# A change to a kernel

A Trainium2 kernel in raw Bass. Each change is traced through the code before it is run; then its result is given, and at the end why.

## The inputs

From the reference program:

~~~python
kernel_name = 'mk_adj_preln_d1_adj_512_c38185'
_drawn_inputs = setup_inputs
def setup_inputs(seed: int = 0):
    np.random.seed(seed)
    _w = jnp.asarray
    def _rec_inputs():
        import jax
        import jax.numpy as jnp
        _gk = jax.random.key(seed)
        x = -0.0005963 + 1.001 * jax.random.normal(jax.random.fold_in(_gk, 1), (6144, 512), jnp.float32)
        _w = (1.0 + jnp.arange(6144, dtype=jnp.float32)) ** -0.5
        _w = _w / _w.mean()
        _pij = jnp.clip(0.000651042 * _w[:, None] * _w[None, :], 0.0, 1.0)
        _a = jax.random.uniform(jax.random.fold_in(_gk, 2), (6144, 6144)) < _pij
        adj = _a.astype(jnp.int32)
        return x, adj
    x, adj = _rec_inputs()
    def _L0_gnn_setup():
        import jax, jax.numpy as jnp
        import numpy as np
        N = 6144
        IN_FEATS = 512
        OUT_FEATS = 64
        NHEADS = 8
        ALPHA = 0.2
        NEG_BIG = -9000000000000000.0
        key = jax.random.key(seed)
        k_x, k_adj, k_w, k_a1, k_a2 = jax.random.split(key, 5)
        x = jax.random.normal(k_x, (N, IN_FEATS), dtype=jnp.float32)
        adj = jax.random.randint(k_adj, (N, N), 0, 2, dtype=jnp.int32)
        gain = 1.414
        bw = gain * np.sqrt(6.0 / (IN_FEATS + OUT_FEATS))
        W = jax.random.uniform(k_w, (NHEADS, IN_FEATS, OUT_FEATS), jnp.float32, -bw, bw)
        ba = gain * np.sqrt(6.0 / (OUT_FEATS + 1))
        a1 = jax.random.uniform(k_a1, (NHEADS, OUT_FEATS), jnp.float32, -ba, ba)
        a2 = jax.random.uniform(k_a2, (NHEADS, OUT_FEATS), jnp.float32, -ba, ba)
        return {'x': x, 'adj': adj, 'W': W, 'a1': a1, 'a2': a2}
    _L0_gnn_all = _L0_gnn_setup()
    _L0_gnn_in = {k: v for k, v in _L0_gnn_all.items() if k in ('W', 'a1', 'a2', )}
    del _L0_gnn_all
    return {
        "x": x,
        "adj": adj,
        "L0_gnn_W": _L0_gnn_in["W"],
        "L0_gnn_a1": _L0_gnn_in["a1"],
        "L0_gnn_a2": _L0_gnn_in["a2"],
    }
def setup_inputs(seed=0):
    import zlib
    import numpy as np
    out = dict(_drawn_inputs(seed))
    spreads = {}
    factors = {}
    for name, (base, spread) in spreads.items():
        noise = np.random.default_rng([zlib.crc32(name.encode()), seed]).standard_normal(out[name].shape)
        drawn = base * np.exp(spread * noise) if base else spread * noise
        out[name] = jnp.asarray(drawn.astype(out[name].dtype))
    for name, factor in factors.items():
        out[name] = (out[name] * factor).astype(out[name].dtype)
    return out
~~~

## The kernel

This version passes the check below. Parts that the changes do not touch are left out, as marked.

~~~python
import concourse.bass as bass
from concourse import mybir
from contextlib import ExitStack
F32 = mybir.dt.float32
BF16 = mybir.dt.bfloat16
I32 = mybir.dt.int32
ALU = mybir.AluOpType
ACT = mybir.ActivationFunctionType
AX = mybir.AxisListType
P = 128
N = 6144
D = 512
H = 8
F = 64
HF = H * F
TILES = N // P
KC = D // P
TABLE = HF + H
# ... lines 19 to 24 left out
GROUP = 1024
GROUPS = N // GROUP
XB = 6
EARLY = 30
HALF = N // 2
PACK = 4
def cuts(shares, inside=(), narrowest=8):
    marks = {0, N} | set(range(0, N, 512)) | set(inside)
    marks |= {narrowest * round(N * (k / shares) ** 2 / narrowest) for k in range(1, shares)}
    marks = sorted(marks)
    kept = [0]
    for m in marks[1:]:
        if m - kept[-1] >= narrowest:
            kept.append(m)
    return list(zip(kept[:-1], kept[1:]))
def even_shares(shares):
    marks = [max(8 * PACK * (k > 0), N * k * k // (shares * shares)) for k in range(shares + 1)]
    return list(zip(marks[:-1], marks[1:]))
class Visit:
    def __init__(self, tile, lo, hi, segments, slots, blocks, kind, place, first, last):
# ... lines 45 to 47 left out
        self.kind, self.place, self.first, self.last = kind, place, first, last
# ... lines 49 to 53 left out
def make_visits():
# ... lines 55 to 57 left out
    for k in range(8):
        visits.append(Visit(0, eighths[k], eighths[k + 1], fine, 40, (1, 3), "A", k, k == 0, k == 7))
    half = even_shares(16)
    for k, (lo, hi) in enumerate(((0, 1536), (1536, N))):
        visits.append(Visit(1, lo, hi, half, 24, (4, 3), "B", k, k == 0, k == 1))
    middle = even_shares(8)
    for t in range(2, 12):
        visits.append(Visit(t, 0, N, middle, 24, edge_blocks(t), "B", t, True, True))
    wide = even_shares(4)
    for t in range(12, TILES):
        visits.append(Visit(t, 0, N, wide, 16, edge_blocks(t), "C", t - 12, True, True))
# ... lines 69 to 74 left out
SEGMENTS = max(len(v.segments) for v in VISITS)
# ... lines 76 to 78 left out
class Unit:
    def __init__(self, parts, group):
        v = VISITS[parts[0]]
        self.parts, self.group, self.tile, self.kind, self.slots = parts, group, v.tile, v.kind, v.slots
        self.direct, self.rest, self.first, self.last = v.direct, v.rest, v.first, v.last
        self.n = len(parts)
        self.tiles = len({VISITS[k].tile for k in parts})
        self.last = VISITS[parts[-1]].last
        self.directs, self.rests = self.n * v.direct, self.n * v.rest
        self.blocks = self.directs + self.rests
def make_units():
    units, v, group = [], 0, 0
    while v < len(VISITS):
# ... lines 92 to 94 left out
        whole = a.first and a.last and b.first and b.last
        n = 2 if alike and b is not a and (whole or a.tile == b.tile) else 1
        units.append(Unit(list(range(v, v + n)), group))
        group += units[-1].last
        v += n
    return units
UNITS = make_units()
U = len(UNITS)
GROUPED = [u for u in UNITS if u.last]
BLOCKS = max(u.blocks for u in UNITS)
RESTS = max(u.rests for u in UNITS)
# ... lines 106 to 120 left out
def segments_of(t):
    return [(lo // PACK, hi // PACK) for lo, hi in LAYOUTS[layout_of(t)]]
def buffer_of(i):
    return i % 6 if i < 2 * EARLY else (i - 2 * EARLY) % 3
# ... lines 125 to 139 left out
def pack(nc, act, sb, t, half):
# ... lines 141 to 147 left out
    nc.scalar.activation(words.bitcast(mybir.dt.uint8), sb["adj_rows"][buffer_of(i)][:], ACT.Square, bias=sb["eight"][:], scale=-17.0,
                         accum_out=sb["sums"][:, t, half:half + 1]).then_inc(sb["checked"], 1)
def greatest(nc, dve, sb, t, n):
    lo, hi = segments_of(t)[n]
# ... lines 152 to 155 left out
    if n == len(segments_of(t)) - 1:
        ins.then_inc(sb["best_found"], 1)
def search(nc, dve, sb, t, n):
    lo, hi = segments_of(t)[n]
# ... lines 160 to 163 left out
    if n == len(segments_of(t)) - 1:
# ... lines 165 to 189 left out
def fall(nc, dve, sb, t):
# ... lines 191 to 193 left out
    for v, first, segments in shares_of(t):
        places = sb["places"][:, t % 2, 8 * first:8 * (first + segments)].unsqueeze(1).to_broadcast([P, PACK, 8 * segments])
        ins = nc.vector.scalar_tensor_tensor(by_byte(sb["falling"], first, segments), places, -float(PACK),
                                             by_byte(sb["bases"][layout_of(t)], first, segments), ALU.mult, ALU.add)
# ... lines 198 to 207 left out
def scan_step(nc, dve, sb, t, n, first):
    segments = len(segments_of(t))
# ... lines 210 to 226 left out
def spread_over(costs, rounds):
    whole, done, rounds_of = sum(costs), 0.0, []
    for c in costs:
        rounds_of.append(min(rounds - 1, int((done + c / 2) / whole * rounds)))
        done += c
    return rounds_of
def scan_cost(t, n):
    segments = segments_of(t)
    lo, hi = segments[n % len(segments)]
    return 0.3 + 0.00107 * (hi - lo)
def setup(nc, sb, x, adj, W, a1, a2):
    with ExitStack() as ctx:
# ... lines 239 to 244 left out
        def _(sp):
            sp.dma_start(sb["x_rows"][:, 0], x[0:P]).then_inc(sb["x_loaded"][0], 16)
# ... lines 247 to 251 left out
            for u in range(1, 3):
                sp.dma_start(sb["x_rows"][:, u], x[u * P:(u + 1) * P]).then_inc(sb["x_loaded"][u], 16)
            load_adj(sp, sb, adj, 0)
            load_adj(sp, sb, adj, 1)
            for u in range(3, XB):
                sp.dma_start(sb["x_rows"][:, u], x[u * P:(u + 1) * P]).then_inc(sb["x_loaded"][u], 16)
# ... lines 258 to 265 left out
            nc.gpsimd.iota(sb["digits"][:], [[-1, N]], base=N + 1, channel_multiplier=0, allow_small_or_imprecise_dtypes=True)
            for t, segments in LAYOUTS.items():
                for _, first, count in shares_of(t):
                    for b in range(PACK):
                        for s in range(count):
                            nc.gpsimd.memset(by_byte(sb["bases"][t], first, count)[:, b, 8 * s:8 * s + 8], float(N + 1 - b - segments[first + s][0]))
            nc.gpsimd.memset(sb["eight"][:], 8.0)
        @block.vector
        def _(dve):
            def fold(kc):
                dve.wait_ge(product_done, kc + 1)
                nc.vector.tensor_reduce(sb["Wa"][:, kc, :], product[:, kc % 2].rearrange("p a h f -> p (a h) f"),
                                        AX.X, ALU.add).then_inc(folded, 1)
            dve.wait_ge(a_loaded, 32)
            for kc in range(KC):
                dve.wait_ge(w_loaded, 16 * KC)
                if kc >= 2:
                    dve.wait_ge(folded, kc - 1)
                nc.vector.tensor_tensor(product[:, kc % 2], sb["W"][:, kc, :].rearrange("p (h f) -> p h f", h=H)
                                        .unsqueeze(1).to_broadcast([P, 2, H, F]), a_rows[:], ALU.mult).then_inc(product_done, 1)
                if kc >= 1:
                    fold(kc - 1)
            fold(KC - 1)
def project_and_scan(nc, sb, x, adj, table):
# ... lines 290 to 297 stand in the diff
    scanned_in = {t: r[-1] for t, r in rounds_of.items()}
    act_items = [(t, half) for t in range(EARLY) for half in range(2)]
    act_round = [max(0, rounds_of[t][0] - 1) for t, half in act_items]
    assert all(act_round[2 * t] >= scanned_in[t - 2] for t in range(2, EARLY))
    with ExitStack() as ctx:
        def buf(name, shape, dtype=F32):
            return ctx.enter_context(nc.sbuf_tensor(name, shape, dtype))
        def psum(name, shape):
            return ctx.enter_context(nc.psum_tensor(name, shape, F32))
        def sem(name):
            return ctx.enter_context(nc.semaphore(name))
        stats = buf("stats", [P, TILES, 6])
        both, gap = buf("both", [P, TILES, 3]), buf("gap", [P, TILES, 3])
        weight_of_gap, minus_half, eps = buf("weight_of_gap", [P, 1]), buf("minus_half", [P, 1]), buf("eps", [P, 1])
        squares, std, rstd, scaled, shift = (buf(n, [P, TILES]) for n in ("squares", "std", "rstd", "scaled", "shift"))
        normed, normedT, h_rows = buf("normed", [P, 2, D]), buf("normedT", [P, 2, KC, P]), buf("h_rows", [P, HB, TABLE])
        keys = buf("keys", [P, N])
        crowd = buf("crowd", [P, 2, SEGMENTS * 8])
        found = buf("found", [P, 2, SLOTS["A"]])
        psT, psH, psS = psum("psT", [P, 2, KC, P]), psum("psH", [P, 2, HF]), psum("psS", [P, 2, 512])
        stored = [sem(f"stored{u}") for u in range(HB)]
        stats_done, moment_step, squares_done, std_done = sem("stats_done"), sem("moment_step"), sem("squares_done"), sem("std_done")
        rstd_done, scaled_done, shift_done, norm_done = sem("rstd_done"), sem("scaled_done"), sem("shift_done"), sem("norm_done")
        transposed, normedT_done, projected = sem("transposed"), sem("normedT_done"), sem("projected")
        h_copied, added, consts_set = sem("h_copied"), sem("added"), sem("consts_set")
        segments_done, crowd_step, crowd_done = sem("segments_done"), sem("crowd_step"), sem("crowd_done")
        block = ctx.enter_context(nc.Block())
        @block.sync
        def _(sp):
            for t in range(TILES):
                if t >= 1:
                    sp.wait_ge(h_copied, t)
                    sp.dma_start(table[(t - 1) * P:t * P], h_rows[:, (t - 1) % HB]).then_inc(stored[(t - 1) % HB], 16)
                if t + XB < TILES:
                    sp.wait_ge(norm_done, t + 1)
                    sp.dma_start(x_rows[:, t % XB], x[(t + XB) * P:(t + XB + 1) * P]).then_inc(x_loaded[t % XB], 16)
                for i in range(6, 2 * EARLY + 3):
# ... lines 335 to 337 left out
            sp.dma_start(table[(TILES - 1) * P:TILES * P], h_rows[:, (TILES - 1) % HB]).then_inc(stored[(TILES - 1) % HB], 16)
            for u in range(HB):
                sp.wait_ge(stored[u], 16 * (TILES // HB))
        @block.vector
        def _(dve):
            def moments(t):
                if t < TILES:
                    dve.wait_ge(x_loaded[t % XB], 16 * (t // XB + 1))
                    nc.vector.bn_stats(stats[:, t], x_rows[:, t % XB]).then_inc(stats_done, 1)
            def scale(t):
# ... lines 348 to 350 left out
            def key(g):
# ... lines 352 to 354 left out
                ins = nc.vector.scalar_tensor_tensor(keys[:, cols], sb["adj_rows"][half][:, g * GROUP - half * HALF:(g + 1) * GROUP - half * HALF],
                                                     float(STEP), sb["digits"][:, cols], ALU.mult, ALU.add)
                if g == GROUPS - 1:
                    ins.then_inc(sb["keyed"], 1)
            searches = [(which, j, lo, hi) for which, v in enumerate(shares) for j, (lo, hi) in enumerate(v.segments)]
            ends = [sum(len(v.segments) for v in shares[:which + 1]) for which in range(len(shares))]
            cuts_before = [sum(2 * (v.slots // 8) - 1 for v in shares[:which]) for which in range(len(shares))]
            def longest(n):
                which, j, lo, hi = searches[n]
                dve.wait_ge(sb["keyed"], 1)
                nc.vector.max(crowd[:, which % 2, 8 * j:8 * j + 8], keys[:, lo:hi]).then_inc(segments_done, 1)
            def crowded(which):
                v, u, cut = shares[which], which % 2, cuts_before[which]
# ... lines 368 to 372 left out
                begin, end = ends[which], ends[min(which + 1, len(shares) - 1)]
                for n in range(steps):
# ... lines 375 to 377 left out
                    if n % 2 == 0:
                        nc.vector.max(best, crowd[:, u, 0:width]).then_inc(crowd_step, 1)
                    else:
                        nc.vector.match_replace(crowd[:, u, 0:width], best, crowd[:, u, 0:width], -1.0).then_inc(crowd_step, 1)
# ... lines 382 to 385 left out
                nc.vector.tensor_scalar(sb["info" + v.kind][:, v.place, 0:v.slots], found[:, u, 0:v.slots],
                                        -float(STEP), 0.0, ALU.add, ALU.max).then_inc(crowd_done, 1)
# ... lines 388 to 390 left out
            scale(0)
            scale(1)
            for t in range(TILES):
                moments(t + 3)
                scale(t + 2)
                for (kind, what, _), r in zip(dve_items, dve_round):
                    if r != t:
                        continue
                    if kind == "key":
                        key(what)
                    elif kind == "crowd":
# ... lines 402 to 404 left out
            rank_last(nc, dve, sb, EARLY - 1)
        @block.scalar
        def _(act):
            def deviation(t):
                if t < TILES:
                    act.wait_ge(squares_done, t + 1)
                    nc.scalar.activation(std[:, t:t + 1], squares[:, t:t + 1], ACT.Sqrt, bias=eps[:], scale=1.0 / D).then_inc(std_done, 1)
            def norm(t):
                if t < TILES:
# ... lines 414 to 416 left out
                    nc.scalar.activation(normed[:, t % 2], x_rows[:, t % XB], ACT.Relu, bias=shift[:, t:t + 1],
                                         scale=rstd[:, t:t + 1]).then_inc(norm_done, 1)
# ... lines 419 to 423 left out
            def h_out(t):
                act.wait_ge(projected, t + 1)
                if t >= HB:
                    act.wait_ge(stored[t % HB], 16 * (t // HB))
                    act.wait_ge(added, t - HB + 1)
                nc.scalar.activation(h_rows[:, t % HB, 0:HF], psH[:, t % 2], ACT.Copy)
                nc.scalar.activation(sb["s12"][:, :, t], psS[:, t % 2, 0:2 * H].rearrange("p (a h) -> p a h", a=2), ACT.Copy)
                nc.scalar.activation(h_rows[:, t % HB, HF:TABLE], psS[:, t % 2, H:2 * H], ACT.Copy).then_inc(h_copied, 1)
# ... lines 432 to 472 left out
        def _(pool):
# ... lines 474 to 478 left out
            def spread(t):
# ... lines 480 to 482 left out
                nc.gpsimd.tensor_tensor(both[:, t], stats[:, t, 0:3], stats[:, t, 3:6], ALU.add).then_inc(moment_step, 1)
# ... lines 484 to 489 left out
                nc.gpsimd.tensor_tensor(squares[:, t:t + 1], both[:, t, 2:3], gap[:, t, 2:3], ALU.add).then_inc(squares_done, 1)
# ... lines 491 to 497 left out
            def add_up(t):
# ... lines 499 to 501 left out
                nc.gpsimd.tensor_tensor(sb["node_sum"][:], sb["node_sum"][:], h_rows[:, t % HB, 0:HF], ALU.add).then_inc(added, 1)
# ... lines 503 to 512 left out
def plan(nc, sb, table):
    first_late = next(k for k, v in enumerate(VISITS) if v.tile >= EARLY)
    E, C = first_late, first_late - FIRST["C"]
    kinds = (("A", 0, 8), ("B", 8, 20), ("C", 20, E))
    with ExitStack() as ctx:
        def buf(name, shape, dtype=F32):
            return ctx.enter_context(nc.sbuf_tensor(name, shape, dtype))
        def sem(name):
            return ctx.enter_context(nc.semaphore(name))
        used = {kind: buf("used" + kind, [P, v1 - v0, SLOTS[kind]]) for kind, v0, v1 in kinds}
        degree, half = buf("degree", [P, E]), buf("half", [P, E])
        listed, empty = buf("listed", [P, E]), buf("empty", [P, E])
        falling = buf("falling_col", [P, E, DIRECT])
        in_slots, in_rows = buf("in_slots", [P, EARLY]), buf("in_rows", [P, EARLY])
        most, hi_lo, ext = buf("most", [P, 2 * H]), buf("hi_lo", [H, 2]), buf("ext", [H, 2 * H])
        bound8, spread = buf("bound8", [P, 2 * H]), buf("spread", [P, H])
        raw, bound, flags = buf("raw", [P, TILES, H]), sb["bound"], sb["flags"]
        mean_row = buf("mean_row", [1, 2, TABLE])
# ... lines 531 to 534 left out
        made, step, summed, stored = sem("made"), sem("step"), sem("summed"), sem("mean_stored")
        degrees_ready, extremes_ready = sem("degrees_ready"), sem("extremes_ready")
        mean_ready, filled = sem("mean_ready"), sem("filled")
# ... lines 538 to 550 left out
        def _(dve):
# ... lines 552 to 561 left out
            did(nc.vector.tensor_reduce(in_rows[:], sb["sums"][:, 0:EARLY], AX.X, ALU.add))
            settle()
            for kind, v0, v1 in kinds:
                did(nc.vector.tensor_reduce(degree[:, v0:v1], used[kind][:], AX.X, ALU.add))
# ... lines 566 to 568 left out
            did(nc.vector.tensor_reduce(in_slots[:, 0:1], degree[:, 0:8], AX.X, ALU.add))
            did(nc.vector.tensor_reduce(in_slots[:, 1:2], degree[:, 8:10], AX.X, ALU.add))
            did(nc.vector.tensor_copy(in_slots[:, 2:EARLY], degree[:, 10:E]))
# ... lines 572 to 575 left out
            for v0, v1 in runs(0, E, lambda v: (v.kind, v.direct)):
                w = VISITS[v0]
                did(nc.vector.tensor_scalar(falling[:, v0:v1, 0:w.direct], sb["info" + w.kind][:, w.place:w.place + v1 - v0, 0:w.direct],
                                            -1.0, float(N + 1), ALU.mult, ALU.add))
            did(nc.vector.tensor_scalar(empty[:, 0:1], in_slots[:, 0:1], 0.0, None, ALU.is_equal))
            did(nc.vector.tensor_scalar(empty[:, 8:9], in_slots[:, 1:2], 0.0, None, ALU.is_equal))
            did(nc.vector.tensor_scalar(empty[:, 10:E], in_slots[:, 2:EARLY], 0.0, None, ALU.is_equal))
# ... lines 583 to 598 left out
            did(nc.vector.scalar_tensor_tensor(sb["neg_centre"][:, 0:E], psA[:, 0:E], 1.0, half[:], ALU.mult, ALU.add))
            settle()
            did(nc.vector.tensor_scalar(sb["neg_centre"][:, 0:E], sb["neg_centre"][:, 0:E], -1.0, 0.5, ALU.mult, ALU.add))
# ... lines 602 to 604 left out
            did(nc.vector.tensor_tensor(raw[:], S1(sb), bound8[:, 0:H].unsqueeze(1).to_broadcast([P, TILES, H]), ALU.add))
# ... lines 606 to 616 left out
            for kind, c in (("A", 8), ("B", 12), ("C", COUNT["C"])):
                info, s = sb["info" + kind], SLOTS[kind]
                did(nc.vector.tensor_copy(info[:, :, s + 1:s + 2], sb["row_no"][:].unsqueeze(2).to_broadcast([P, c, 1])))
                shares = {"A": [(0, 8, 0, 1)], "B": [(0, 2, 1, 1), (2, 12, 2, 10)], "C": [(0, 36, 12, 36)]}[kind]
                for p0, p1, t0, nt in shares:
# ... lines 622 to 626 left out
            did(nc.vector.tensor_scalar(in_rows[:], in_rows[:], -64.0 * N, None, ALU.add))
            settle()
            did(nc.vector.scalar_tensor_tensor(flags[:, 0:EARLY], in_slots[:], 17.0, in_rows[:], ALU.mult, ALU.not_equal))
# ... lines 630 to 633 left out
            did(nc.vector.tensor_scalar(mean_row[:, 0, 0:HF], psC[0:1, 0:HF], 1.0 / N, None, ALU.mult))
            did(nc.vector.tensor_copy(mean_row[:, 0, HF:TABLE], bound8[0:1, 0:H]))
            did(nc.vector.memset(mean_row[:, 1, HF:TABLE], NEG_BIG))
# ... lines 637 to 639 left out
        def _(pe):
# ... lines 641 to 648 left out
            nc.tensor.matmul(psC[:, 0:HF], sb["ones"][:], sb["node_sum"][:], start=True, stop=True).then_inc(summed, 1)
        @block.sync
        def _(sp):
            sp.wait_ge(mean_ready, 1)
            sp.dma_start(table[N:N + 2].rearrange("(o r) d -> o r d", o=1), mean_row[:]).then_inc(stored, 16)
            sp.wait_ge(stored, 16)
def attend_edges(nc, sb, x, adj, table, out):
    AHEAD, TURNS, RING = 3, 4, 36
    late = next(u for u, w in enumerate(UNITS) if w.tile >= EARLY)
    COUNTED = late - 6
    dve_items = [(t, n) for t in range(EARLY, TILES) for n in range(2 * len(segments_of(t)))]
    dve_round = spread_over([scan_cost(*item) for item in dve_items], COUNTED)
    rounds_of = {t: [r for (s, _), r in zip(dve_items, dve_round) if s == t] for t in range(EARLY, TILES)}
    scanned_in = {t: r[-1] for t, r in rounds_of.items()}
    act_items = [(t, half) for t in range(EARLY, TILES) for half in range(2)]
    act_round = [rounds_of[t][0] - 1 for t, half in act_items]
    E = next(k for k, v in enumerate(VISITS) if v.tile >= EARLY)
    LV, E0 = V - E, E - FIRST["C"]
    def ring(size):
        at, places, olds = 0, [], []
        for u, w in enumerate(UNITS):
            at = at if at + w.blocks <= size else 0
            old = [k for k in range(u) if places[k] < at + w.blocks and at < places[k] + UNITS[k].blocks]
            places.append(at)
            olds.append(max(old, default=-1))
            at += w.blocks
        return places, olds
    node_at, node_old = ring(RING)
    with ExitStack() as ctx:
        def buf(name, shape, dtype=F32):
            return ctx.enter_context(nc.sbuf_tensor(name, shape, dtype))
        def psum(name, shape):
            return ctx.enter_context(nc.psum_tensor(name, shape, F32))
        def sem(name):
            return ctx.enter_context(nc.semaphore(name))
        longest = max(u.rest for u in UNITS)
        edge_no, list_no = buf("edge_no", [P, longest * P]), buf("list_no", [P, longest])
        owner = buf("owner", [P, 2, RESTS * P])
        facts = buf("facts", [P, AHEAD, max(w.rests * (w.slots + INFO) for w in UNITS)])
        slot, key = buf("slot", [P, RESTS]), buf("key", [P, RESTS])
        chosen = buf("chosen", [P, RESTS * 40])
        column = buf("list_column", [P, AHEAD, RESTS], mybir.dt.uint32)
        nodes = buf("nodes", [P, RING, TABLE])
# ... lines 692 to 711 stand in the diff
        block = ctx.enter_context(nc.Block())
        xt = x.rearrange("(t p) d -> p t d", p=P)
        ot = out.rearrange("(t p) d -> p t d", p=P)
        owned = [sum(w.n for w in UNITS[:u]) for u in range(U + 1)]
        def landed(u):
            return 16 * sum(w.blocks for w in UNITS[u % AHEAD:u + 1:AHEAD])
        def looked(array, w):
            width = w.slots + INFO
            return array[:, 0:w.rests * width].rearrange("p (q c) -> p q c", c=width)
        def by_head(ap):
            return ap.rearrange("p q (h f) -> p q h f", h=H)
        def by_part(ap, w):
            return ap.rearrange("p (a k) h -> p a k h", a=w.n)
        def of_parts(src, w):
            if w.tiles < w.n:
                return src[:, w.tile:w.tile + 1].unsqueeze(2).to_broadcast([P, w.n, w.direct, H])
            return src[:, w.tile:w.tile + w.n].unsqueeze(2).to_broadcast([P, w.n, w.direct, H])
        def group_of(g):
            w = GROUPED[g]
            return w, UNITS.index(w)
        @block.gpsimd
        def _(pool):
            nc.gpsimd.iota(edge_no[:], [[1, longest * P]], base=0, channel_multiplier=0, allow_small_or_imprecise_dtypes=True).then_inc(made, 1)
            nc.gpsimd.iota(list_no[:], [[P, longest]], base=0, channel_multiplier=1, allow_small_or_imprecise_dtypes=True).then_inc(made, 1)
            nc.gpsimd.memset(falling[:], float(N + 1)).then_inc(late_cleared, 1)
# ... lines 737 to 744 stand in the diff
                    pool.wait_ge(shifted, 2 * (u - AHEAD) + 2)
                if node_old[u] >= 0:
                    pool.wait_ge(summed, node_old[u] + 1)
                if u == late:
                    pool.wait_ge(late_planned, 1)
                for i, v in enumerate(w.parts):
                    for j in range(w.direct):
                        nc.gpsimd.indirect_dma_start(out=nodes[:, node_at[u] + i * w.direct + j], out_offset=None, in_=table,
                                                     in_offset=bass.IndirectOffsetOnAxis(ap=sb["column"][:, v, j:j + 1], axis=0)
                                                     ).then_inc(gathered[k], 16)
                pool.wait_ge(columns, u + 1)
                for q in range(w.rests):
                    nc.gpsimd.indirect_dma_start(out=nodes[:, node_at[u] + w.directs + q], out_offset=None, in_=table,
                                                 in_offset=bass.IndirectOffsetOnAxis(ap=column[:, k, q:q + 1], axis=0)
                                                 ).then_inc(gathered[k], 16)
                if u >= 4 and UNITS[u - 4].last:
                    add_x(UNITS[u - 4].group)
            for u in range(U - 4, U):
# ... lines 763 to 782 stand in the diff
            for k in range(2):
                sp.wait_ge(stored[k], 16 * ((len(GROUPED) + 1 - k) // 2))
        @block.scalar
        def _(act):
            def square(u):
                if u >= U:
                    return
                w = UNITS[u]
                if u == late:
                    act.wait_ge(late_planned, 1)
                if u >= 2:
                    act.wait_ge(looked_up, u - 1)
                for i, v in enumerate(w.parts):
                    nc.scalar.activation(owner[:, u % 2, i * w.rest * P:(i + 1) * w.rest * P], edge_no[:, 0:w.rest * P], ACT.Square,
                                         bias=sb["neg_centre"][:, v:v + 1]).then_inc(squared, 1)
            def facts_out(u):
                if u >= U:
                    return
                w = UNITS[u]
                act.wait_ge(looked_up, u + 1)
                if u >= AHEAD:
                    act.wait_ge(shifted, 2 * (u - AHEAD) + 2)
                nc.scalar.activation(looked(facts[:, u % AHEAD], w), looked(psC, w), ACT.Copy).then_inc(facts_done, 1)
            def grow(g):
                w, o = GROUPED[g], g % 2
                act.wait_ge(agg_done, g + 1)
                if g >= 2:
                    act.wait_ge(stored[o], 16 * (g // 2))
                nc.scalar.activation(result[:, o, 0:w.tiles], agg[:, o, 0:w.tiles], ACT.Relu, scale=-1.0).then_inc(below_done, 1)
                act.wait_ge(below_done, g + 1)
                nc.scalar.activation(result[:, o, 0:w.tiles], result[:, o, 0:w.tiles], ACT.Exp, scale=-1.0).then_inc(grown_done, 1)
            act.wait_ge(made, 1)
            square(0)
            square(1)
            facts_out(0)
            square(2)
            facts_out(1)
            square(3)
            facts_out(2)
            for item, r in zip(act_items, act_round):
                if r < 0:
                    pack(nc, act, sb, *item)
            for u, w in enumerate(UNITS):
                due = [item for item, r in zip(act_items, act_round) if r == u]
                act.wait_ge(shifted, 2 * u + 2)
                if u >= 2:
                    act.wait_ge(summed, u - 1)
                nc.scalar.activation(psW[:, 0:w.blocks], score[:, 2, 0:w.blocks], ACT.Exp).then_inc(weights, 1)
                nc.scalar.activation(weight[:, u % 2, 0:w.blocks], score[:, 2, 0:w.blocks], ACT.Exp).then_inc(weights_kept, 1)
                facts_out(u + 3)
                square(u + 4)
                for item in due[:1]:
                    pack(nc, act, sb, *item)
                if u >= 1 and UNITS[u - 1].last:
                    grow(UNITS[u - 1].group)
                for item in due[1:]:
                    pack(nc, act, sb, *item)
            grow(UNITS[U - 1].group)
        @block.vector
        def _(dve):
            dve.wait_ge(made, 2)
            def own(u):
                if u >= U:
                    return
                w = UNITS[u]
# ... lines 848 to 852 left out
            def front(u):
                if u >= U:
                    return
                w = UNITS[u]
# ... lines 857 to 869 left out
                nc.vector.tensor_reduce(key[:, 0:q], pick, AX.X, ALU.add).then_inc(front_step, 1)
# ... lines 871 to 873 left out
                nc.vector.tensor_scalar(column[:, u % AHEAD, 0:q], key[:, 0:q], -1.0, float(N + 1), ALU.mult, ALU.add).then_inc(columns, 1)
            def turn(u):
                if u >= U:
                    return
                w = UNITS[u]
# ... lines 879 to 885 left out
            def score_edges(u):
                w = UNITS[u]
# ... lines 888 to 890 left out
                nc.vector.tensor_tensor(by_part(score[:, 0, 0:d], w), by_part(nodes[:, n0:n0 + d, HF:TABLE], w), of_parts(S1(sb), w),
                                        ALU.add).then_inc(added_s, 1)
                nc.vector.tensor_tensor(score[:, 0, d:b], nodes[:, n0 + d:n0 + b, HF:TABLE], rows[:, :, s + 2:s + 2 + H],
                                        ALU.add).then_inc(added_s, 1)
# ... lines 895 to 897 left out
                dve.wait_ge(leaky, u + 1)
                if u >= 1:
                    dve.wait_ge(weights_kept, u)
                nc.vector.tensor_tensor(by_part(score[:, 2, 0:d], w), by_part(score[:, 1, 0:d], w), of_parts(sb["bound"], w),
                                        ALU.subtract).then_inc(shifted, 1)
                nc.vector.tensor_tensor(score[:, 2, d:b], score[:, 1, d:b], rows[:, :, s + 2 + H:s + INFO],
                                        ALU.subtract).then_inc(shifted, 1)
            def weigh(u):
                w = UNITS[u]
                n0 = node_at[u]
                dve.wait_ge(weights, u + 1)
                for lo, hi in ((0, w.directs), (w.directs, w.blocks)):
                    rows = by_head(nodes[:, n0 + lo:n0 + hi, 0:HF])
                    nc.vector.tensor_tensor(rows, rows, psW[:, lo:hi].unsqueeze(3).to_broadcast([P, hi - lo, H, F]),
                                            ALU.mult).then_inc(weighted, 1)
            def normalise(g):
                w, u = group_of(g)
                o = g % 2
                dve.wait_ge(summed, u + 1)
                nc.vector.reciprocal(recip[:, 0:w.tiles * H], psD[:, o, 0:w.tiles * H]).then_inc(recips, 1)
                dve.wait_ge(recips, g + 1)
                if g >= 2:
                    dve.wait_ge(bent, g - 1)
                nc.vector.tensor_tensor(by_head(agg[:, o, 0:w.tiles]), by_head(psO[:, o, 0:w.tiles]),
                                        recip[:, 0:w.tiles * H].rearrange("p (a h) -> p a h", h=H).unsqueeze(3)
                                        .to_broadcast([P, w.tiles, H, F]), ALU.mult).then_inc(agg_done, 1)
            def finish(g):
                w, o = GROUPED[g], g % 2
                dve.wait_ge(grown_done, g + 1)
                nc.vector.scalar_tensor_tensor(result[:, o, 0:w.tiles], result[:, o, 0:w.tiles], -1.0, agg[:, o, 0:w.tiles],
                                               ALU.add, ALU.max).then_inc(bent, 1)
            steps = [0]
            def did(ins):
                steps[0] += 1
                ins.then_inc(late_step, 1)
            def settle():
                dve.wait_ge(late_step, steps[0])
            def count_late():
                info, s, flags = sb["infoC"], SLOTS["C"], sb["flags"]
                dve.wait_ge(sb["cut_step"], cut_count(TILES))
                dve.wait_ge(sb["checked"], 2 * TILES)
                dve.wait_ge(late_cleared, 1)
                did(nc.vector.tensor_scalar(used[:], info[:, E0:E0 + LV, 0:s], 0.0, None, ALU.is_gt))
                for v0, v1 in runs(E, V, lambda v: v.direct):
                    d = VISITS[v0].direct
                    did(nc.vector.tensor_scalar(falling[:, v0 - E:v1 - E, 0:d], info[:, v0 - FIRST["C"]:v1 - FIRST["C"], 0:d],
                                                -1.0, float(N + 1), ALU.mult, ALU.add))
                settle()
                did(nc.vector.tensor_reduce(degree[:], used[:], AX.X, ALU.add))
                did(nc.vector.tensor_reduce(late_sums[:], sb["sums"][:, EARLY:TILES], AX.X, ALU.add))
                settle()
                did(nc.vector.tensor_scalar(late_sums[:], late_sums[:], -64.0 * N, None, ALU.add))
                did(nc.vector.tensor_tensor(listed[:], degree[:], sb["taken"][:, E:V], ALU.subtract))
                did(nc.vector.tensor_scalar(empty[:], degree[:], 0.0, None, ALU.is_equal))
                settle()
                nc.vector.tensor_scalar(listed[:], listed[:], 0.0, None, ALU.max).then_inc(late_counted, 1)
                did(nc.vector.tensor_tensor(falling[:, :, 0:1], falling[:, :, 0:1], empty[:].unsqueeze(2), ALU.subtract))
                did(nc.vector.scalar_tensor_tensor(flags[:, EARLY:TILES], degree[:], 17.0, late_sums[:],
# ... lines 956 to 961 left out
            def place_late():
# ... lines 963 to 965 left out
                did(nc.vector.scalar_tensor_tensor(sb["neg_centre"][:, E:V], psC[:, 0:LV], 1.0, half[:], ALU.mult, ALU.add))
# ... lines 967 to 972 left out
                nc.vector.tensor_scalar(sb["neg_centre"][:, E:V], sb["neg_centre"][:, E:V], -1.0, 0.5,
                                        ALU.mult, ALU.add).then_inc(late_planned, 1)
# ... lines 975 to 982 left out
            for u in range(U):
# ... lines 984 to 986 left out
                if u >= 2 and UNITS[u - 2].last:
                    finish(UNITS[u - 2].group)
                weigh(u)
                turn(u + 2)
                if u >= 1 and UNITS[u - 1].last:
                    normalise(UNITS[u - 1].group)
                for (t, n), r in zip(dve_items, dve_round):
                    if r == u:
                        scan_step(nc, dve, sb, t, n, EARLY)
# ... lines 996 to 1000 left out
            finish(UNITS[U - 2].group)
            normalise(UNITS[U - 1].group)
            finish(UNITS[U - 1].group)
# ... lines 1004 to 1008 left out
        def _(pe):
            def look_up(u):
                if u >= U:
                    return
                w = UNITS[u]
# ... lines 1014 to 1024 left out
            def sum_rows(u):
                w, o, n0 = UNITS[u], UNITS[u].group % 2, node_at[u]
                if w.first and w.group >= 2:
                    pe.wait_ge(agg_done, w.group - 1)
                for i in range(w.n):
                    to, opens, ends = (0, w.first and i == 0, w.last and i == w.n - 1) if w.tiles < w.n else (i, w.first, w.last)
                    pe.wait_ge(weighted, 2 * u + 1)
                    pe.wait_ge(weights_kept, u + 1)
                    for j in range(w.direct):
                        q, a = i * w.direct + j, opens and j == 0
                        nc.tensor.matmul(psO[:, o, to], sb["ident"][:], nodes[:, n0 + q, 0:HF], start=a, stop=False)
# ... lines 1036 to 1038 left out
                    for j in range(w.rest):
                        r, z = i * w.rest + j, ends and j == w.rest - 1
                        nc.tensor.matmul(psO[:, o, to], to_row[:, u % TURNS, r], nodes[:, n0 + w.directs + r, 0:HF], start=False, stop=z)
# ... lines 1042 to 1047 left out
            for u in range(U):
# ... lines 1049 to 1056 left out
            pe.wait_ge(facts_done, U)
            nc.tensor.matmul(psC[0:1, 0:1], worst[:], sb["ones"][:, 0:1], start=True, stop=True).then_inc(worst_summed, 1)
def lay_out_s2(nc, sb, s2_rows):
    BATCH = 4
    with ExitStack() as ctx:
# ... lines 1062 to 1066 left out
        stored = ctx.enter_context(nc.semaphore())
# ... lines 1068 to 1088 left out
        def _(sp):
            sp.wait_ge(copied, TILES // BATCH // 2)
            sp.wait_ge(copied_odd, TILES // BATCH // 2)
            sp.dma_start(s2_rows[0:H // 2], s2T[0:H // 2]).then_inc(stored, 16)
            sp.wait_ge(stored, 16)
# ... lines 1094 to 1099 left out
def dense_attention(nc, sb, x, adj, table, s2_rows, out):
# ... lines 1101 to 1103 left out
    with ExitStack() as ctx:
# ... lines 1105 to 1118 left out
        sem = lambda name: ctx.enter_context(nc.semaphore(name))
        pair_loaded, adj_loaded, x_loaded = sem("pair_loaded"), sem("adj_loaded"), sem("x_loaded")
        barred_done, scores_done = sem("barred_done"), sem("scores_done")
        max_part, max_done = sem("max_part"), sem("max_done")
        leaky_done, probs_done = sem("leaky_done"), sem("probs_done")
        transposed, probsT_done, summed_bank = sem("transposed"), sem("probsT_done"), sem("summed_bank")
        fin_part, fin_neg, fin_exp, fin_done = sem("fin_part"), sem("fin_neg"), sem("fin_exp"), sem("fin_done")
        stored = sem("stored")
# ... lines 1127 to 1129 left out
        def _(sp):
            sp.sem_inc(stored, 16)
            with sp.Fori(0, PAIRS) as g:
# ... lines 1133 to 1137 left out
                with sp.Fori(0, TILES) as t:
# ... lines 1139 to 1142 left out
                    sp.dma_start(x_part[:], x.rearrange("(t p) d -> t p d", p=P)[bass.ds(t, 1)][0][:, bass.ds(g * PAIR * F, PAIR * F)]
                                 ).then_inc(x_loaded, 16)
                    sp.wait_ge(fin_done, step + 2)
                    sp.dma_start(out.rearrange("(t p) d -> t p d", p=P)[bass.ds(t, 1)][0][:, bass.ds(g * PAIR * F, PAIR * F)],
                                 fin[:, 3]).then_inc(stored, 16)
            sp.wait_ge(stored, 16 * PAIRS * TILES + 16)
        @block.vector
        def _(dve):
            for ahead in (fin_done, barred_done, scores_done, fin_neg):
                dve.sem_inc(ahead, 1)
            with dve.Fori(0, PAIRS) as g:
                with dve.Fori(0, TILES) as t:
# ... lines 1155 to 1161 left out
                    for u in range(PAIR):
                        s1 = S1(sb)[:, bass.ds(t, 1), bass.ds(g * PAIR + u, 1)].rearrange("p a b -> p (a b)")
                        nc.vector.scalar_tensor_tensor(probs[:, u], barred[:], s1, s2b[:, u], ALU.add, ALU.add).then_inc(scores_done, 1)
# ... lines 1165 to 1182 left out
                    dve.wait_ge(stored, 16 * step + 16)
# ... lines 1184 to 1188 left out
                    dve.wait_ge(x_loaded, 16 * step + 16)
                    nc.vector.scalar_tensor_tensor(fin[:, 3], fin[:, 0], 0.0, x_part[:], ALU.max, ALU.add).then_inc(fin_neg, 1)
                    dve.wait_ge(fin_neg, 2 * step + 3)
                    dve.wait_ge(fin_exp, step + 1)
                    nc.vector.scalar_tensor_tensor(fin[:, 3], fin[:, 2], -1.0, fin[:, 3], ALU.add, ALU.add).then_inc(fin_done, 1)
# ... lines 1194 to 1236 left out
def build(nc, x, adj, W, a1, a2, out):
    table = nc.dram_tensor("table", (N + 2, TABLE), F32).ap()
    s2_rows = nc.dram_tensor("s2_rows", (H, N), F32).ap()
    with ExitStack() as ctx:
        def buf(name, shape, dtype=F32):
            return ctx.enter_context(nc.sbuf_tensor(name, shape, dtype))
        sb = {name: buf(name, shape) for name, shape in (("ident", [P, P]), ("ones", [P, P]),
                                                         ("s12", [P, 2, TILES, H]))}
        sb["flag"] = buf("flag", [1, 1], I32)
        with ExitStack() as edges:
# ... lines 1247 to 1273 left out
            sb["adj_loaded"] = [edges.enter_context(nc.semaphore(f"adj_loaded{u}")) for u in range(6)]
            with ExitStack() as scan:
                for name, shape, dtype in (("W", [P, KC, HF], F32), ("Wa", [P, KC, 2 * H], F32), ("x_rows", [P, XB, D], F32),
                                           ("digits", [P, N], F32), ("node_sum", [P, HF], F32), ("adj_rows3", [P, HALF], I32),
                                           ("adj_rows4", [P, HALF], I32), ("adj_rows5", [P, HALF], I32)):
                    sb[name] = scan.enter_context(nc.sbuf_tensor("sb_" + name, shape, dtype))
                sb["adj_rows"] = [sb[f"adj_rows{k}"] for k in range(6)]
                sb["x_loaded"] = [scan.enter_context(nc.semaphore(f"x_loaded{u}")) for u in range(XB)]
# ... lines 1282 to 1291 left out
def kernel(**inputs):
# ... lines 1293 to 1298 left out
    for name in _INS:
        a = _np.ascontiguousarray(inputs[name])
        arrays[f"in_{name}_dram"] = a
        args.append(nc.dram_tensor(f"in_{name}_dram", a.shape, _mybir.dt.from_np(a.dtype), kind="ExternalInput").ap())
    for i, (shape, dtype) in enumerate(_OUTS):
        dt = _mybir.dt.from_np(_np.dtype(dtype))
        args.append(nc.dram_tensor(f"out_{i}_dram", shape, dt, kind="ExternalOutput").ap())
# ... lines 1306 to 1309 left out
~~~

## The check

Each version is built for the chip and then run in the instruction-level simulator with its race detector on. The run must end, and the outputs must be finite and agree with the reference within bounds. A version can fail by a data race, a semaphore race, a deadlock, NaN or inf, wrong values, a read of memory that it has not written, or a refusal by the build. The simulator fills memory that was never written with NaN and refuses most reads of bytes that still belong to an earlier tile.

## Change 1, to the kernel above

~~~diff
--- before.py
+++ after.py
@@ -290,8 +290,11 @@
     x_rows, x_loaded = sb["x_rows"], sb["x_loaded"]
     HB = 3
     shares = [v for v in VISITS if v.tile == 0]
-    dve_items = [("key", g, 1.15) for g in range(GROUPS)] + [("crowd", k, 4.1) for k in range(len(shares))]
-    dve_items += [("scan", (t, n), scan_cost(t, n)) for t in range(1, EARLY) for n in range(2 * len(segments_of(t)))]
+    dve_items = [("key", g, 1.15) for g in range(GROUPS)]
+    for t in range(1, EARLY):
+        dve_items += [("scan", (t, n), scan_cost(t, n)) for n in range(2 * len(segments_of(t)))]
+        if t % 2 and t // 2 < len(shares):
+            dve_items.append(("crowd", t // 2, 4.1))
     dve_round = spread_over([c for _, _, c in dve_items], TILES)
     rounds_of = {t: [r for (kind, what, _), r in zip(dve_items, dve_round) if kind == "scan" and what[0] == t] for t in range(1, EARLY)}
     rounds_of[0] = [r for (kind, _, _), r in zip(dve_items, dve_round) if kind == "key"]
@@ -692,20 +695,20 @@
         to_row = buf("to_row", [P, TURNS, RESTS, P])
         score, weight = buf("score", [P, 3, BLOCKS, H]), buf("weight", [P, 2, BLOCKS, H])
         recip, agg = buf("recip", [P, 2 * H]), buf("agg", [P, 2, 2, HF])
-        kept, result = (buf(n, [P, 2, 2, HF]) for n in ("kept", "result"))
+        result = buf("result", [P, 2, 2, HF])
         used, degree, half, listed, empty = (buf(n, [P, LV] + more) for n, more in (
             ("late_used", [SLOTS["C"]]), ("late_degree", []), ("late_half", []), ("late_listed", []), ("late_empty", [])))
         falling, late_sums, worst, flag_f = buf("late_falling", [P, LV, DIRECT]), buf("late_sums", [P, LV]), buf("worst", [P, 1]), buf("flag_f", [1, 1])
         psC, psO, psD = psum("psC", [P, 512]), psum("psO", [P, 2, 2, HF]), psum("psD", [P, 2, 512])
         psW = psum("psW", [P, 64, H])
         gathered = [sem(f"gathered{u}") for u in range(AHEAD)]
-        x_loaded, stored = ([sem(f"{n}{u}") for u in range(2)] for n in ("xe_loaded", "out_stored"))
+        x_added, stored = ([sem(f"{n}{u}") for u in range(2)] for n in ("x_added", "out_stored"))
         made = sem("counted")
         squared, owners, looked_up, facts_done = sem("squared"), sem("owners"), sem("looked_up"), sem("facts_done")
         front_step, columns, added_s, leaky, shifted = sem("front_step"), sem("columns"), sem("added_s"), sem("leaky"), sem("shifted")
         turned, weights, weighted, summed = sem("turned"), sem("weights"), sem("weighted"), sem("rows_summed")
         weights_kept = sem("weights_kept")
-        below_done, agg_done, grown_done, finished = sem("below_done"), sem("agg_done"), sem("grown_done"), sem("finished")
+        below_done, agg_done, grown_done = sem("below_done"), sem("agg_done"), sem("grown_done")
         recips, bent = sem("recips"), sem("bent")
         late_step, late_counted, late_placed, late_planned = sem("late_step"), sem("late_counted"), sem("late_placed"), sem("late_planned")
         worst_ready, worst_summed, late_cleared = sem("worst_ready"), sem("worst_summed"), sem("late_cleared")
@@ -737,8 +740,7 @@
             def add_x(g):
                 w, o = GROUPED[g], g % 2
                 pool.wait_ge(bent, g + 1)
-                pool.wait_ge(x_loaded[o], 16 * (g // 2 + 1))
-                nc.gpsimd.tensor_tensor(result[:, o, 0:w.tiles], result[:, o, 0:w.tiles], kept[:, o, 0:w.tiles], ALU.add).then_inc(finished, 1)
+                nc.gpsimd.dma_start(result[:, o, 0:w.tiles], xt[:, w.tile:w.tile + w.tiles], accum_op=ALU.add).then_inc(x_added[o], 16)
             for u, w in enumerate(UNITS):
                 k = u % AHEAD
                 if u >= AHEAD:
@@ -763,20 +765,11 @@
                 add_x(UNITS[u].group)
         @block.sync
         def _(sp):
-            def load_x(g):
-                if g < len(GROUPED):
-                    w = GROUPED[g]
-                    if g >= 2:
-                        sp.wait_ge(finished, g - 1)
-                    sp.dma_start(kept[:, g % 2, 0:w.tiles], xt[:, w.tile:w.tile + w.tiles]).then_inc(x_loaded[g % 2], 16)
-            load_x(0)
-            load_x(1)
-            for u in range(U + 2):
-                if u >= 2 and UNITS[u - 2].last:
-                    g, w = UNITS[u - 2].group, UNITS[u - 2]
-                    sp.wait_ge(finished, g + 1)
+            for u in range(U + 4):
+                if u >= 4 and UNITS[u - 4].last:
+                    g, w = UNITS[u - 4].group, UNITS[u - 4]
+                    sp.wait_ge(x_added[g % 2], 16 * (g // 2 + 1))
                     sp.dma_start(ot[:, w.tile:w.tile + w.tiles], result[:, g % 2, 0:w.tiles]).then_inc(stored[g % 2], 16)
-                    load_x(g + 2)
                 for i in range(2 * EARLY + 3, 2 * TILES):
                     if max(0, act_round[i - 3 - 2 * EARLY]) == u:
                         load_adj(sp, sb, adj, i)
~~~

### Trace

1. The hunks in order.
 - Hunk 1: `dve_items` in `project_and_scan` keeps 6 "key" items first. Each "crowd" item k now follows the scans of tile 2k+1, where all 8 came before the scans. This shifts `dve_round`, `rounds_of`, `act_round` and the SP load rounds.
 - Hunk 2: buffer `kept` and semaphores `xe_loaded*` and `finished` go; `x_added[0..1]` arrives.
 - Hunk 3: `add_x` turns from a GpSimd `tensor_tensor` into a GpSimd accumulating DMA of `xt` into `result`.
 - Hunk 4: on SP, `load_x` goes. The store of a group moves from round (unit+2) to round (unit+4), the loop runs to U+4, and the store waits on `x_added`. The adj loads in the same loop stay at their rounds.

2. Hunk 1, coverage. Odd t = 1, 3, ..., 15 give t//2 = 0..7, and `shares` has 8 visits, so every crowd item appears once and in order. Tile 0 is still listed before `plan`, a later block.

3. Hunk 1, the assert `act_round[2 * t] >= scanned_in[t - 2]`.
 - Costs: keys 6.9, crowds 32.8, tile 1 2(16·0.3+1.64)=12.9, tiles 2–11 8.1 each, tiles 12–29 5.7 each. The sum is about 236 over 48 rounds, or 4.9 a round.
 - From the last scan of t-2 to the first scan of t lies at least one whole tile, 5.7 > 4.9, so the round index rises by at least one. For tile 2, the scans of tile 1 end near 19.8 (round 3 or 4) and keys end in round 1. Tile 2 begins at 23.9, round 4, so its pack is at 3, which is ≥ 1. The assert holds.

4. Hunk 1, SP. Does the earlier schedule stall? Tile 1 first scans at 7.05/4.9, round 1, so its pack is in ACT round 0. Load 6 (buffer 0) then belongs to SP round 0 and has to follow the keys that read buffer 0; `sb["keyed"]` is raised in DVE round 1. DVE round 1 needs x tiles 3 and 4, which `setup` loads (XB = 6). ACT reaches `stored` only at h_out(3). SP therefore gets past. The body of `load_adj` is left out, so its exact wait is not visible.

5. Hunk 1, crowd state. `crowd`, `found[:, u]` and `crowd_step` are used by crowded/longest in the same relative order, and `keys` has no later writer in the printed lines. Interleaved scans add only other work on the DVE queue.

6. Hunk 3, legality. The Trainium skill's DMA page ties accumulation during a DMA to SWDGE, issued from GpSimd. This DMA is issued from there, fp32 to fp32, with shapes [P, tiles, 512] on both sides. The destination is SBUF and each element is named once.

7. Hunk 3, ordering. The accumulate reads and writes `result[:, o]` after `pool.wait_ge(bent, g + 1)`, and `bent` comes from `finish(g)`. The store waits `x_added[g % 2]` at 16(g//2+1), the full count. Could DMAs g and g+2 be in flight on one semaphore? `bent` for g+2 needs `grown_done`, then `below_done`, then grow(g+2), which waits `stored[o]` at 16((g+2)//2). That store waited for `x_added` of g. They are chained, so the counts are unambiguous.

8. Hunk 4. The removed waits are on `finished`. `finished` protected `kept` and the store; `kept` is gone and the store has `x_added`. The range U+4 reaches the last unit U-1 at round U+3, so every group is stored.

9. Hunk 4, does the later store place close a cycle with the adj loads beside it? The printed units: tile 0's 8 visits, paired when alike, give units 0–3 (group 0). Tile 1's two visits, if paired, are unit 4 (group 1). Tiles 2–3, if paired, are unit 5 (group 2) and tiles 4–5 unit 6 (group 3). Part of the pairing test is left out, but consecutive whole-tile units are each `last`, paired or not.

10. The ACT loop in round u is: pack `due[:1]`, then `grow(UNITS[u - 1].group)`, then pack `due[1:]`. `act_round = [rounds_of[t][0] - 1 for t, half in act_items]` gives both halves of a tile the same round, so any round with packs has at least two, one before grow and at least one after.

11. The round numbers. Late scans cost 5.7 a tile, 18 tiles, 102.3. With late = 19, as full pairing gives, COUNTED = 13, so 7.9 a round. Tile 40 starts at 56.9, round 7, and tile 41 at 62.6+0.2, round 7 (62.8/7.88 = 7.97). Both have act round 6, so the due items in round 6 are i = 80, 81, 82, 83. Tile 42 starts at 68.3, round 8, with act round 7: i = 84, 85.

12. SP in round u issues load i when `act_round[i - 3 - 2 * EARLY]` equals u. From i = 60 `buffer_of` is (i-60) % 3, so load i overwrites the buffer that pack(i-3) reads. `load_adj` is left out, but the load cannot be safe unless it waits for that pack, likely on `checked`. In round 6 these are loads 83, 84, 85, 86, needing packs 80, 81, 82, 83.

13. ACT round 6: pack(80), then grow(2) for unit 5. g = 2 gives `act.wait_ge(stored[0], 16)`, the store of group 0, whose last unit is 3.
 - Before: that store stood in SP round 5, ahead of round 6's loads.
 - Now: `u >= 4 and UNITS[u - 4].last` puts it in SP round 7, behind them.

14. Following it: SP round 6 issues load 83 (pack 80 done), then load 84 needs pack(81). Pack(81) is in `due[1:]`, after grow(2) on ACT's in-order stream. Grow(2) needs store 0, and store 0 is in SP round 7 behind load 84. ACT waits for SP and SP waits for ACT.

15. Would a different round table escape? In a later round u with a pack, grow(g) of unit u-1 needs the store of group g-2, unit u-3, now in SP round u+1. SP round u holds the load that needs `due[1]`. The same cycle stands at u = 7 (tile 42: grow(3) needs group 1, unit 4, SP round 8; load 88 needs pack 85) and in later pack rounds. It does not hang on the exact cost rounding or on the hidden pairing. In rounds 0 to 4, grow has no g ≥ 2, so the first trips pass.

16. The others do not break it. Pool's accumulate of group 0 is issued in pool iteration 7 and may land, but SP never reaches the store. DVE stops on `grown_done` in `finish`, and PE and pool follow.

17. Weighing. The reordered scan, the accumulating DMA and its counts hold in the printed lines. The moved store meets a certain cycle with the adj loads on SP and the split packs on ACT, on any timing. One unseen element is `load_adj`'s wait; without it the loads would already overwrite buffers still being read. The forecast is a hang in `attend_edges` around round 6, with no output completed.

Verdict before the run: it deadlocks (chance of passing: 5 in 100).

### Result

The version deadlocked.

~~~text
DeadlockException: Deadlock detected!
simulate(): machine quiescent with 10 timeline(s) still parked — deadlock:
  Core 0: ACT waits for SP, SP waits for ACT.
  The program has branches, so an instruction said to be still to come may never run.
  Core 0: ACT is stuck at I-6045 (Activation, kernel.py:804): out_stored1 (Sem158) is 0 and must be >= 16. SP I-5773 (DMACopy, kernel.py:772) would add 16, but comes 1 instruction after I-5771, where SP is stuck; 13 more instructions would add to it.
  Core 0: SP is stuck at I-5771 (DMACopy, kernel.py:139): checked (Sem103) is 79 and must be >= 80. ACT I-6051 (Activation, kernel.py:148) would add 1, but comes 3 instructions after I-6045, where ACT is stuck; 16 more instructions would add to it.
  Core 0: PL is stuck at I-5151 (DMACopy, kernel.py:743): bent (Sem178) is 3 and must be >= 4. DVE I-7054 (TensorScalarPtr, kernel.py:920) would add 1, but DVE is stuck at it; 25 more instructions would add to it.
  Core 0: DVE is stuck at I-7054 (TensorScalarPtr, kernel.py:920): grown_done (Sem176) is 3 and must be >= 4. ACT I-6047 (Activation, kernel.py:806) would add 1, but comes 1 instruction after I-6045, where ACT is stuck; 25 more instructio
~~~

## Trying a fix

Step 15 found this cycle at u = 7: ACT's `grow(3)` awaits `out_stored1` at 16 (0 now), while SP's adj load, one instruction before that store, awaits `checked` at 80 (79 now). The message is cut. Group 1's store must precede the adj load where SP is stuck.

~~~diff
--- before.py
+++ after.py
@@ -766,7 +766,7 @@
         @block.sync
         def _(sp):
-            for u in range(U + 4):
-                if u >= 4 and UNITS[u - 4].last:
-                    g, w = UNITS[u - 4].group, UNITS[u - 4]
+            for u in range(U + 3):
+                if u >= 3 and UNITS[u - 3].last:
+                    g, w = UNITS[u - 3].group, UNITS[u - 3]
                     sp.wait_ge(x_added[g % 2], 16 * (g // 2 + 1))
                     sp.dma_start(ot[:, w.tile:w.tile + w.tiles], result[:, g % 2, 0:w.tiles]).then_inc(stored[g % 2], 16)
~~~

Round u now stores unit u-3 before its loads, just what `grow` of unit u-1 needs. The new risk is SP waiting for pool iteration u+1; the version before the change already waited for iteration u+2 in round u, so this demands less. The last unit is stored in round U+2, inside the range. The pool already waited at group 3's accumulate, so three had issued; only later left-out lines remain a doubt. Chance of passing: 90 in 100.

The patched version passed the check.

The run confirms that storing unit u-3 ahead of round u's loads breaks the cycle in the simulator; the patched version was not run on a chip. It cures the fault and keeps the accumulating DMA. It gives up one of the store's two rounds of delay. Issuing all of `due` before `grow` is another place to mend, which was not run. "u = 7" rests on the left-out pairing test. No run tested hunk 1 alone.

## Why change 1 failed

A store that `grow` in ACT round u awaits has to precede, in SP's queue, every load that needs a pack placed behind that `grow`. With one unit per group there, the store of unit u-3 stood in SP round u-1 before the change, ahead of round u's loads. The change put it in SP round u+1, behind them.

The rule comes from the code's issue order and the message. The waits are real semaphore waits on in-order sequencers, so a chip would hang too (not run). The Trainium skill's page on debugging hangs names unsatisfiable semaphore waits as a cause of hangs.

The trace in hindsight. Step 10 and the general part of step 15 decided it: packs split around `grow`, and the store one SP round too late.

False:
- Step 12, "In round 6 these are loads 83, 84, 85, 86": the stuck load waits for 80 packs, so it is load 82, needing item 79.
- Steps 13 and 14, "Grow(2) needs store 0, and store 0 is in SP round 7 behind load 84": grown_done is 3, so `grow(2)` passed, and load 84 comes after the stuck load. The stuck pair is `grow(3)` and group 1's store.
- Step 16, "SP never reaches the store": group 0's store comes before group 1's, which is the next instruction after the stuck load in SP's order. It had landed, since `grow(2)` waits for it and passed.
- Step 11, "the due items in round 6 are i = 80, 81, 82, 83": item 79 is still due in the round of `grow(3)`, which is round 7 at the earliest, so these items come later.
- Step 15, "grow(3) needs group 1, unit 4, SP round 8; load 88 needs pack 85": the load that meets `grow(3)` is load 82, which needs item 79.
- Step 17, "with no output completed": group 0's store had landed. The hang itself comes in round 7 at the earliest, so "around round 6" names too early a round.

Steps 9 and 11 rested on the hidden pairing test. The message's counts give 29 groups, where full pairing gives 25. `load_adj`'s wait on `checked`, inferred in step 12, is confirmed.

To carry over. When a store is moved later in a queue that also issues loads, list what each load waits for, and check whether that producer stands behind a wait for the same store. Compare buffer depth with the new delay in rounds.
